# A change to a kernel

A Trainium2 kernel in raw Bass. Each change is traced through the code before it is run; then its result is given, and at the end why.

## The inputs

The reference program's inputs, by name, type and shape:

~~~text
L0_attn_x: float32 [8, 512, 128]
L0_attn_Wq: float32 [1024, 128]
L0_attn_Wk: float32 [1024, 128]
L0_attn_Wv: float32 [1024, 128]
L0_attn_Wo: float32 [128, 1024]
L0_attn_bo: float32 [128]
L0_attn_q_scale: float32 [16, 1, 64]
L0_attn_k_scale: float32 [16, 1, 64]
L0_ffn_proj_w: float32 [8, 128]
L0_ffn_proj_b: float32 [8]
L0_ffn_expert_bias: float32 [8]
L0_ffn_fc1_w: float32 [8, 256, 128]
L0_ffn_fc1_b: float32 [8, 256]
L0_ffn_fc2_w: float32 [8, 128, 256]
L0_ffn_fc2_b: float32 [8, 128]
L0_ffn_sh1_w: float32 [512, 128]
L0_ffn_sh1_b: float32 [512]
L0_ffn_sh2_w: float32 [128, 512]
L0_ffn_sh2_b: float32 [128]
L0_c: float32 [8, 128]
L0_wmod: float32 [128, 768]
~~~

## The kernel

This version passes the check below. Parts that the changes do not touch are left out, as marked.

~~~python
from contextlib import ExitStack
import concourse.bass as bass
from concourse import mybir
P = 128
ALU = mybir.AluOpType
ACT = mybir.ActivationFunctionType
AX = mybir.AxisListType
F32 = mybir.dt.float32
F32R = mybir.dt.float32r
I32 = mybir.dt.int32
U32 = mybir.dt.uint32
LN_EPS = 1e-5
# ... lines 13 to 15 left out
EXPERTS_PER_TOKEN = 2
CAP_NUM, CAP_DEN = 5, 4
# ... lines 18 to 38 left out
def adaln_attention_moe(nc, x, Wq, Wk, Wv, Wo, bo, q_scale, k_scale, proj_w, proj_b, expert_bias,
                        fc1_w, fc1_b, fc2_w, fc2_b, sh1_w, sh1_b, sh2_w, sh2_b, c, wmod, out):
    B, N, C = x.shape
    H, DH = q_scale.shape[0], q_scale.shape[2]
    E, EH = fc1_b.shape
    SH = sh1_b.shape[0]
    NT = N // P
    HP = H // 2
    TT = B * NT
    T = B * N
    CAP = -(-(-(-T * EXPERTS_PER_TOKEN // E)) * CAP_NUM // CAP_DEN)
# ... lines 50 to 53 left out
    with ExitStack() as whole:
        whole.enter_context(nc.allow_non_contiguous_dma(reason="a few small vectors go on partitions"))
        def alloc(scope):
            def sb(name, shape, dt=F32):
                return scope.enter_context(nc.sbuf_tensor(name, shape, dt))
            def pb(name, shape=(P, 512)):
                return scope.enter_context(nc.psum_tensor(name, list(shape), F32))
            def sem(name):
                return scope.enter_context(nc.semaphore(name))
            return sb, pb, sem
        sb, pb, sem = alloc(whole)
        x1_all = sb("x1_all", [P, TT, C])
        h2_all = sb("h2_all", [P, T])
        z_all = sb("z_all", [P, TT, E])
        ident = sb("ident", [P, P])
# ... lines 69 to 73 left out
        bank = [pb(f"bank{i}") for i in range(3)]
        T2 = pb("T2", (P, 2, 512))
# ... lines 76 to 81 left out
        TILES = SH // P + E * (EH // P)
        SHT = SH // P
# ... lines 84 to 86 left out
        beyond_raw = free[:, 2 * TILES * P:]
        gate_rows = free[:, 0:E * N].rearrange("p (e n) -> p e n", e=E)
# ... lines 89 to 103 left out
        with ExitStack() as scope:
# ... lines 105 to 155 left out
            def ln_rows(act, b, count):
                act.wait_ge(shift_done, count + 1)
                after(act, hlnT_ready, count)
                for t in range(NT):
                    last = nc.scalar.activation(h_ln[:, t], tile_of(b, t), ACT.Identity, scale=rstd[:, t:t + 1],
                                                bias=ln_shift[:, t:t + 1])
                last.then_inc(hln_done, 1)
            with ExitStack() as scope0:
# ... lines 164 to 187 left out
                with nc.Block() as block:
# ... lines 189 to 208 left out
                    def _(pool):
                        nc.gpsimd.memset(ident[:], 0.0).then_inc(s_ident, 1)
                        pool.wait_ge(s_ident, 1)
                        nc.gpsimd.affine_select(out=ident[:], in_=ident[:], compare_op=ALU.not_equal, fill=1.0,
                                                base=0, pattern=[[-1, P]], channel_multiplier=1).then_inc(s_ident, 1)
# ... lines 214 to 218 left out
                    def _(pe):
                        pe.wait_ge(s_ident, 2)
                        for n in range(4):
                            pe.wait_ge(s_w[n], 16)
                            for half in range(2):
                                for r in range(4):
                                    chunk = 4 * half + r
                                    src = raw[:, n, chunk] if n < 3 else raw_o[:, chunk * P:(chunk + 1) * P]
                                    last = nc.tensor.transpose(bank[2 * n + half][:, r * P:(r + 1) * P], src, ident[:])
# ... lines 228 to 230 left out
                        for v in range(6):
                            last = nc.tensor.matmul(bank[0][:, v * B:(v + 1) * B], wmod_sb[:, v * C:(v + 1) * C],
# ... lines 233 to 316 left out
            S_BANK, O_BANK, PJ_BANK = bank[0:3], bank[5], bank[6]
            FRONT_BANKS = bank[0:7] + bank[0:1]
            XT_BANK = M_BANK = bank[7]
# ... lines 320 to 390 left out
            with nc.Block() as block:
# ... lines 392 to 400 left out
                def _(pe):
# ... lines 402 to 412 left out
                    def transpose_q(w, hp, free):
                        pe.wait_ge(qn_done, 2 * w + 1)
                        after(pe, *free)
                        for t in range(NT):
                            last = nc.tensor.transpose(XT_BANK[:, t * P:(t + 1) * P], qkv[:, hp % 4, t, 0:P], ident[:])
                        last.then_inc(qt_ready, 1)
                    def transpose_k(w, hp):
                        pe.wait_ge(qn_done, 2 * w + 2)
                        pe.wait_ge(ql_done, w + 1)
                        for t in range(NT):
                            last = nc.tensor.transpose(XT_BANK[:, t * P:(t + 1) * P], qkv[:, hp % 4, t, P:2 * P], ident[:])
                        last.then_inc(kt_ready, 1)
                    def scores(u, hp, pair):
# ... lines 426 to 431 left out
                        for q, k in ((QH, KH), (QH, KL), (QL, KH)):
                            for head in range(2):
                                rows = slice(head * DH, (head + 1) * DH)
                                last = nc.tensor.matmul(s_bank(hp, 2 * pair + head)[:], own[rows, q, toks], own[rows, k],
# ... lines 436 to 438 left out
                    def transpose_probs(u, pair):
                        pe.wait_ge(p_done, S_TILES * u + 2 * pair + 2)
                        before, count = ((t_act, 0), (t_dve, 1), (t_act, 1), (t_dve, 2))[pair]
                        after(pe, before, 2 * u + count)
                        pe.nop(nofuse=True)
                        for head in range(2):
                            for j in range(NT):
                                for half in range(2):
                                    rows = slice(half * DH, (half + 1) * DH)
                                    at = (NT * head + j) * DH
                                    last = nc.tensor.transpose(T2[:, half, at:at + DH],
# ... lines 450 to 452 left out
                    def inverse_rows(u, *free):
# ... lines 454 to 456 left out
                        for t in range(NT):
                            last = nc.tensor.transpose(XT_BANK[:, t * P:(t + 1) * P],
                                                       inv_wide[:, t].rearrange("p h d -> p (h d)"), ident[:])
                        last.then_inc(r_ready, 1)
                    def weigh_values(u, hp, j):
# ... lines 462 to 465 left out
                        for head in range(2):
                            rows = slice(head * DH, (head + 1) * DH)
                            cols = slice(2 * P + head * DH, 2 * P + (head + 1) * DH)
                            last = nc.tensor.matmul(O_BANK[rows, :], qkv[:, hp % 4, j, cols],
# ... lines 470 to 472 left out
                    def project_out(b, k, *free):
# ... lines 474 to 476 left out
                        for hp in (2 * k, 2 * k + 1):
                            nc.tensor.matmul(M_BANK[:], wo_h[:, hp], oT_h[:, hp], start=(hp == 2 * k), stop=False)
                            nc.tensor.matmul(M_BANK[:], wo_l[:, hp], oT_h[:, hp], start=False, stop=False)
                            last = nc.tensor.matmul(M_BANK[:], wo_h[:, hp], oT_l[:, hp], start=False, stop=(hp == 2 * k + 1))
                        last.then_inc(y_ready, 1)
                    def transpose_y(b, *free):
# ... lines 483 to 485 left out
                        for t in range(NT):
                            last = nc.tensor.transpose(M_BANK[:, t * P:(t + 1) * P], m_out[:, t * P:(t + 1) * P], ident[:])
                        last.then_inc(yT_ready, 1)
                    def transpose_ln(nth, *free):
# ... lines 490 to 492 left out
                        for t in range(NT):
                            last = nc.tensor.transpose(M_BANK[:, t * P:(t + 1) * P], h_ln[:, t], ident[:])
                        last.then_inc(hlnT_ready, 1)
                    def router(b, *free):
# ... lines 497 to 499 left out
                        for t in range(NT):
                            last = nc.tensor.matmul(M_BANK[:, t * E:(t + 1) * E], m_out[:, t * P:(t + 1) * P], projT[:],
# ... lines 502 to 526 left out
                    def slot(b, hp, main=True):
                        u = HP * b + hp
                        earlier = units_before(b, hp)
# ... lines 530 to 571 left out
                def _(act):
# ... lines 573 to 587 left out
                    def exponentials(u, hp, i):
# ... lines 589 to 592 left out
                        nc.scalar.activation(probs[:, i % 4], s_bank(hp, i)[:], ACT.Exp, bias=neg_max[:, i:i + 1],
                                             accum_out=row_sum[:, hp % 2, i:i + 1]).then_inc(p_done, 1)
# ... lines 595 to 620 left out
                    def slot(b, hp, main=True):
                        u = HP * b + hp
                        earlier = units_before(b, hp)
# ... lines 624 to 674 left out
                def _(dve):
# ... lines 676 to 712 left out
                    def take_mod(dst, cols, b, done, free):
                        after(dve, *free)
                        for k, v in enumerate(cols):
                            last = nc.vector.tensor_copy(dst[:, k:k + 1], modT[:, v, bass.ts(b, 1)])
# ... lines 717 to 725 left out
                    def add_y(b, k):
# ... lines 727 to 731 left out
                        nc.vector.scalar_tensor_tensor(out=m_out[:], in0=M_BANK[:], scalar=mod2[:, 0:1], in1=m_out[:],
                                                       op0=ALU.mult, op1=ALU.add).then_inc(y_more, 1)
                    def residual(b):
                        dve.wait_ge(yT_ready, b + 1)
                        rows = x1_all[:, bass.ts(b, NT)]
                        nc.vector.tensor_tensor(rows, M_BANK[:].rearrange("p (t c) -> p t c", t=NT), rows,
                                                ALU.add).then_inc(x1_done, 1)
                    def logits(b):
                        dve.wait_ge(z_ready, b + 1)
                        rows = z_all[:, bass.ts(b, NT)]
                        nc.vector.tensor_tensor(rows, M_BANK[:, 0:NT * E].rearrange("p (t e) -> p t e", t=NT),
                                                projb_row[:].unsqueeze(1).to_broadcast([P, NT, E]), ALU.add).then_inc(z_done, 1)
# ... lines 744 to 769 left out
                    def slot(b, hp, main=True):
                        u = HP * b + hp
                        earlier = units_before(b, hp)
# ... lines 773 to 823 left out
                def _(pool):
                    def square_projection(w, hp, t):
# ... lines 826 to 829 left out
                        nc.gpsimd.tensor_tensor(sq[:, t], qk, qk, ALU.mult).then_inc(sq_done, 1)
                    def normalise_qk(w, hp):
# ... lines 832 to 835 left out
                        for part in range(2):
                            rows = qkv[:, hp % 4, :, part * P:(part + 1) * P].rearrange("p t (n d) -> p t n d", d=DH)
                            by = scale[:, :, 2 * part:2 * part + 2].unsqueeze(3).to_broadcast([P, NT, 2, DH])
                            nc.gpsimd.tensor_tensor(rows, rows, by, ALU.mult).then_inc(qn_done, 1)
                    def widen(u, hp):
# ... lines 841 to 843 left out
                        nc.gpsimd.tensor_tensor(inv_wide[:], src.unsqueeze(3).to_broadcast([P, NT, 2, DH]),
                                                c1.unsqueeze(2).unsqueeze(3).to_broadcast([P, NT, 2, DH]),
                                                ALU.mult).then_inc(wide_done, 1)
                    def split_o(u, hp):
                        pool.wait_ge(o_done, u + 1)
                        nc.gpsimd.tensor_tensor(oT_h[:, hp % HP], oT[:], c1.to_broadcast([P, N]), ALU.mult).then_inc(oh_done, 1)
                        pool.wait_ge(oh_done, u + 1)
                        nc.gpsimd.tensor_tensor(oT_l[:, hp % HP], oT[:], oT_h[:, hp % HP].bitcast(F32),
                                                ALU.subtract).then_inc(ol_done, 1)
                    def slot(b, hp, main=True):
                        u = HP * b + hp
                        earlier = units_before(b, hp)
                        if earlier >= 1:
# ... lines 857 to 866 left out
                        if earlier >= 2 and not split_late:
# ... lines 868 to 871 left out
                        if earlier >= 2 and split_late:
# ... lines 873 to 885 left out
                    for q in range(H2_EARLY, H2_MID):
                        low_h2(pool, q)
                    inverse_std(pool, h2_nth(LAST))
                    for q in range(H2_MID, B - 1):
# ... lines 890 to 911 stand in the diff
                s_bias = sem("s_bias")
                s_zero = sem("s_zero")
                s_wt = sem("s_wt2")
                s_wh = sem("s_wh2")
                s_wl = sem("s_wl2")
                s_sig = sem("s_sig")
                rt = sem("rt")
# ... lines 919 to 929 stand in the diff
                lo2_done = sem("lo2_done")
                down2_done = sem("down2_done")
                shared_kept = sem("shared_kept")
                def rt_tile(name, shape=(P, TT, E), dt=F32):
                    return sb(name, list(shape), dt)
                prob = rt_tile("prob")
                t1 = rt_tile("t1")
                t2 = rt_tile("t2")
                top1 = rt_tile("top1")
                top2 = rt_tile("top2")
                m1 = rt_tile("m1", (P, TT))
                m2 = rt_tile("m2", (P, TT))
# ... lines 942 to 981 stand in the diff
                    with engine.Fori(1, B) as c:
                        chunk(c)
                def first_chunk(c):
                    return isinstance(c, int) and c == 0
                with nc.Block() as block:
                    @block.sync
                    def _(sp):
                        sp.dma_start(up_bias[:, 0:SHT], sh1_b.rearrange("(r p) -> p r", p=P)).then_inc(s_bias, 16)
                        sp.dma_start(up_bias[:, SHT:], fc1_b.rearrange("e (r p) -> p (e r)", p=P)).then_inc(s_bias, 16)
                        sp.wait_ge(s_zero, 1)
                        sp.dma_start(b2_pad[0:E, :], fc2_b).then_inc(s_bias, 16)
                        sp.wait_ge(s_bias, 48)
                    @block.gpsimd
                    def _(pool):
                        nc.gpsimd.memset(b2_pad[:], 0.0).then_inc(s_zero, 1)
# ... lines 997 to 1004 stand in the diff
                            nc.gpsimd.tensor_tensor(dst, full, hi.bitcast(F32), ALU.subtract).then_inc(s_wl, 1)
                        def chunk(c):
                            for k in range(SHT):
                                n = SHT * c + k
                                pool.wait_ge(hi2_done, n + 1)
                                nc.gpsimd.tensor_tensor(hid_l[:, k], act_out[:, k], hid_h[:, k].bitcast(F32),
                                                        ALU.subtract).then_inc(lo2_done, 1)
# ... lines 1012 to 1014 left out
                        nc.gpsimd.memset(gate_cols[:], 0.0).then_inc(cols_zero, 1)
                        chunks(pool, chunk)
                    @block.tensor
                    def _(pe):
                        def transpose_weights(j):
# ... lines 1020 to 1023 left out
                                pe.wait_ge(s_down, 16)
                            after(pe, s_wh, 2 * (j - 3))
                            raw = weight_group(j)[3]
                            for r in range(4):
                                last = nc.tensor.transpose(bank[j % 4][:, r * P:(r + 1) * P], raw[:, r], ident[:])
# ... lines 1029 to 1036 stand in the diff
                                pe.wait_ge(s_h2l, c + 1)
                            cols = bass.ts(c, N)
                            nc.tensor.matmul(H2_BANK[k % 2][:], up_h[:, k], h2_h[:, cols], start=True, stop=False)
                            nc.tensor.matmul(H2_BANK[k % 2][:], up_l[:, k], h2_h[:, cols], start=False, stop=False)
                            nc.tensor.matmul(H2_BANK[k % 2][:], up_h[:, k], h2_l[:, cols], start=False,
                                             stop=True).then_inc(up2_ready, 1)
                        def down(c, k):
                            if k == 0:
                                after(pe, shared_kept, c)
                            pe.wait_ge(lo2_done, SHT * c + k + 1)
                            nc.tensor.matmul(Y2_BANK[:], down_h[:, k], hid_h[:, k], start=(k == 0), stop=False)
                            nc.tensor.matmul(Y2_BANK[:], down_l[:, k], hid_h[:, k], start=False, stop=False)
                            nc.tensor.matmul(Y2_BANK[:], down_h[:, k], hid_l[:, k], start=False,
                                             stop=(k == SHT - 1)).then_inc(down2_done, 1)
                        def chunk(c):
                            for k in range(SHT):
                                if k % 2 == 0 and not (isinstance(c, int) and SHT * c // 2 + k // 2 >= SEARCHES):
                                    count(SHT // 2 * c + k // 2)
                                up(c, k)
                                if k >= LAG2:
                                    down(c, k - LAG2)
                                elif not first_chunk(c):
                                    down(c - 1, SHT + k - LAG2)
                        for j in range(GROUPS):
# ... lines 1061 to 1084 stand in the diff
                        def high_group(j):
                            act.wait_ge(s_wt, j + 1)
                            after(act, s_wl, j - 1)
                            _, hi, full, _ = weight_group(j)
                            nc.scalar.activation(full, bank[j % 4][:], ACT.Copy).then_inc(s_wh, 1)
                            nc.scalar.activation(hi, bank[j % 4][:], ACT.Copy).then_inc(s_wh, 1)
                        def keep(c):
                            act.wait_ge(down2_done, SHT * (c + 1))
                            nc.scalar.activation(shared[:, bass.ts(c, N)], Y2_BANK[:], ACT.Copy).then_inc(shared_kept, 1)
                        def chunk(c):
                            for k in range(SHT):
                                n = SHT * c + k
                                if k == LAG2 and not first_chunk(c):
# ... lines 1098 to 1104 left out
                                nc.scalar.activation(hid_h[:, k], act_out[:, k], ACT.Copy).then_inc(hi2_done, 1)
                        high_h2(B - 1)
                        for j in range(GROUPS):
                            high_group(j)
                        act.wait_ge(s_bias, 48)
# ... lines 1110 to 1118 stand in the diff
                        def link(instruction, wait=True):
                            steps[0] += 1
                            instruction.then_inc(rt, 1)
                            if wait:
# ... lines 1123 to 1134 stand in the diff
                        link(nc.vector.reciprocal(t1[:], t1[:]))
                        link(nc.vector.tensor_tensor(t1[:], t1[:], ebias_row[:].unsqueeze(1).to_broadcast([P, TT, E]), ALU.add))
                        link(nc.vector.tensor_scalar(t1[:], t1[:], CLIP, None, ALU.max))
                        link(nc.vector.reduce_max(m1[:], t1[:], AX.X))
                        link(nc.vector.reciprocal(m1[:], m1[:]))
                        link(nc.vector.tensor_tensor(t1[:], t1[:], spread(m1), ALU.mult))
                        link(nc.vector.reduce_sum(m1[:], t1[:], AX.X))
                        link(nc.vector.reciprocal(m1[:], m1[:]))
                        link(nc.vector.tensor_tensor(prob[:], t1[:], spread(m1), ALU.mult))
                        def first_max(values, best, choice):
                            link(nc.vector.reduce_max(best[:], values[:], AX.X))
                            link(nc.vector.tensor_tensor(t2[:], values[:], spread(best), ALU.is_equal))
                            link(nc.vector.tensor_tensor(t2[:], t2[:], rev_all, ALU.mult))
                            link(nc.vector.reduce_max(den[:], t2[:], AX.X))
                            link(nc.vector.tensor_tensor(choice[:], rev_all, spread(den), ALU.is_equal))
                        first_max(prob, m1, top1)
                        link(nc.vector.scalar_tensor_tensor(out=t1[:], in0=top1[:], scalar=-2.0, in1=prob[:],
                                                            op0=ALU.mult, op1=ALU.add))
                        first_max(t1, m2, top2)
                        link(nc.vector.tensor_tensor(den[:], m1[:], m2[:], ALU.add))
                        link(nc.vector.tensor_scalar(den[:], den[:], CLIP, None, ALU.max))
                        link(nc.vector.reciprocal(den[:], den[:]))
                        link(nc.vector.tensor_tensor(w1[:], m1[:], den[:], ALU.mult), wait=False)
# ... lines 1158 to 1219 stand in the diff
            gated = sb("gated", [P, 4, N])
            mod3 = sb("mod3", [P, 2])
            H_BANK, Y_BANK, Z_BANK = bank[0:4], bank[4], bank[6]
            gT2_out = sem("gT2_out")
            gT2_in = sem("gT2_in")
            rows_in = [sem(f"rows_in{e}") for e in range(E)]
# ... lines 1226 to 1238 left out
            def over_all(engine, batch):
                batch(0)
                with engine.Fori(1, B) as b:
# ... lines 1242 to 1244 left out
            with nc.Block() as block:
                @block.sync
                def _(sp):
                    def store(b):
                        sp.wait_ge(out_done, b + 1)
                        sp.dma_start(out_tok[bass.ds(b, 1)].rearrange("o p t c -> p (o t) c"),
# ... lines 1251 to 1269 stand in the diff
                    with sp.Fori(2, B) as b:
                        batch(b)
                    store(B - 2)
                    store(B - 1)
                    sp.wait_ge(stored, 16 * B)
                @block.tensor
                def _(pe):
                    def up(b, k):
                        after(pe, gelu_done, ET * b + k - 3)
                        cols = bass.ts(b, N)
                        o, w = H_BANK[k % 4][:], SHT + k
# ... lines 1281 to 1283 left out
                    def down(b, k):
                        if k == 0:
                            after(pe, ysum_done, b)
                            if none_before(b):
                                pe.wait_ge(gT2_in, 16)
                            nc.tensor.matmul(Y_BANK[:], b2_pad[:], gate_cols[:, bass.ts(b, N)], start=True, stop=False)
                        pe.wait_ge((lo_even, lo_odd)[k % 2], ET // 2 * b + k // 2 + 1)
                        w = SHT + k
# ... lines 1292 to 1295 left out
                    def back_to_tokens(b):
                        pe.wait_ge(yc_done, b + 1)
                        after(pe, out_done, b)
                        for t in range(NT):
                            last = nc.tensor.transpose(Z_BANK[:, t * P:(t + 1) * P], yT[:, t * P:(t + 1) * P], ident[:])
                        last.then_inc(z3_ready, 1)
# ... lines 1302 to 1317 left out
                def _(act):
                    def high(b, k):
# ... lines 1320 to 1322 left out
                        nc.scalar.activation(hid_h[:, k % 4], gated[:, k % 4], ACT.Copy).then_inc(hi_done, 1)
# ... lines 1324 to 1329 left out
                    def batch(b):
                        for k in range(ET):
# ... lines 1332 to 1334 left out
                            nc.scalar.activation(act_out[:, k % 4], H_BANK[k % 4][:], ACT.Gelu,
                                                 bias=up_bias[:, SHT + k:SHT + k + 1]).then_inc(gelu_done, 1)
# ... lines 1337 to 1346 left out
                def _(dve):
                    def low(b, k):
                        dve.wait_ge(hi_done, ET * b + k + 1)
                        nc.vector.tensor_tensor(hid_l[:, k % 4], gated[:, k % 4], hid_h[:, k % 4].bitcast(F32),
                                                ALU.subtract).then_inc(lo_odd, 1)
                    def add_shared(b):
                        dve.wait_ge(down_done, ET * (b + 1))
                        after(dve, yc_done, b)
                        nc.vector.tensor_tensor(y_sum[:], Y_BANK[:], shared[:, bass.ts(b, N)], ALU.add).then_inc(ysum_done, 1)
                    def take_mod3(b):
                        after(dve, yc_done, b)
                        for j, v in enumerate((GB, GB_B2)):
                            last = nc.vector.tensor_copy(mod3[:, j:j + 1], modT[:, v, bass.ts(b, 1)])
                        last.then_inc(mod3_done, 1)
                    def add_residual(b):
                        dve.wait_ge(z3_ready, b + 1)
                        rows = x1_all[:, bass.ts(b, NT)]
                        nc.vector.tensor_tensor(rows, Z_BANK[:].rearrange("p (t c) -> p t c", t=NT), rows,
                                                ALU.add).then_inc(out_done, 1)
                    def batch(b):
                        for k in range(ET):
                            n = ET * b + k
                            if k % 2 == 0:
                                dve.wait_ge(rows_in[k // 2], 16 * (b + 1))
# ... lines 1371 to 1374 left out
                            nc.vector.tensor_tensor(gated[:, k % 4], gate_rows[:, k // 2], act_out[:, k % 4],
                                                    ALU.mult).then_inc(gated_done, 1)
# ... lines 1377 to 1390 left out
                def _(pool):
                    def batch(b):
                        for k in range(0, ET, 2):
                            pool.wait_ge(hi_done, ET * b + k + 1)
                            nc.gpsimd.tensor_tensor(hid_l[:, k % 4], gated[:, k % 4], hid_h[:, k % 4].bitcast(F32),
                                                    ALU.subtract).then_inc(lo_even, 1)
# ... lines 1397 to 1416 left out
~~~

## The check

Each version is built for the chip and then run in the instruction-level simulator with its race detector on. The run must end, and the outputs must be finite and agree with the reference within bounds. A version can fail by a data race, a semaphore race, a deadlock, NaN or inf, wrong values, a read of memory that it has not written, or a refusal by the build. The simulator fills memory that was never written with NaN and refuses most reads of bytes that still belong to an earlier tile.

## Change 1, to the kernel above

~~~diff
--- before.py
+++ after.py
@@ -890,22 +890,24 @@
                         low_h2(pool, q)
         with ExitStack() as scope:
             sb, pb, sem = alloc(scope)
+            ROUTE = TT * E
+            SPAN = ROUTE // P
+            assert ROUTE % P == 0 and P % E == 0
             up_h = sb("up_h", [P, TILES, P], F32R)
             up_l = sb("up_l", [P, TILES, P], F32R)
             down_h = sb("down_h", [P, TILES, P], F32R)
             down_l = sb("down_l", [P, TILES, P], F32R)
             up_bias = sb("up_bias", [P, TILES])
             b2_pad = sb("b2_pad", [P, C])
-            gates = sb("gates", [P, TT, E])
-            gatesT = sb("gatesT", [P, TT * E // P, P])
+            gatesT = sb("gatesT", [P, ROUTE])
             gate_cols = sb("gate_cols", [P, T])
-            shared = sb("shared", [P, T])
+            shared = h2_all
             act_out = sb("act_out", [P, 4, N])
             hid_h = sb("hid_h", [P, 4, N], F32R)
             hid_l = sb("hid_l", [P, 4, N], F32R)
             gT2_copied = sem("gT2_copied")
             cols_zero = sem("cols_zero")
-            gate_scratch = nc.dram_tensor("gate_scratch", [TT * E, P], F32).ap()
+            gate_scratch = nc.dram_tensor("gate_scratch", [P, ROUTE], F32).ap()
             scratch_rows = gate_scratch.rearrange("(t e) k -> e t k", e=E)
             with ExitStack() as scope2:
                 sb, pb, sem = alloc(scope2)
@@ -919,11 +921,11 @@
                 consts = sem("consts")
                 count_in = sem("count_in")
                 count_out = sem("count_out")
+                routed = sem("routed")
+                turned = sem("turned")
                 thr = sem("thr")
                 fin_in = sem("fin_in")
                 fin_out = sem("fin_out")
-                gates_done = sem("gates_done")
-                gT2_ready = sem("gT2_ready")
                 up2_ready = sem("up2_ready")
                 gelu2_done = sem("gelu2_done")
                 hi2_done = sem("hi2_done")
@@ -942,40 +944,47 @@
                 den = rt_tile("den", (P, TT))
                 w1 = rt_tile("w1", (P, TT))
                 w2 = rt_tile("w2", (P, TT))
-                ranked = rt_tile("ranked", (P, E, TT))
-                above = rt_tile("above", (P, E, TT))
-                equal = rt_tile("equal", (P, E, TT))
-                before = beyond_raw[:, 3 * E * TT:4 * E * TT].rearrange("p (e t) -> p e t", e=E)
-                not_first = t2[:].rearrange("p t e -> p (t e)").rearrange("p (e t) -> p e t", e=E)
+                ranked = rt_tile("ranked", (P, SPAN, P))
+                weight = rt_tile("weight", (P, SPAN, P))
                 gelu_warm = sb("gelu_warm", [P, 1])
                 rev = rt_tile("rev", (P, E))
                 rev_i = rt_tile("rev_i", (P, E), I32)
-                ones = rt_tile("ones", (P, P))
+                ones = rt_tile("ones", (P, ROUTE))
+                apart = rt_tile("apart", (P, P), I32)
+                same = rt_tile("same", (P, P))
                 earlier = rt_tile("earlier", (P, P))
-                thr_u = rt_tile("thr_u", (P, E), U32)
-                digit = rt_tile("digit", (P, 3, E))
-                next_digit = rt_tile("next_digit", (P, 3, E))
-                digit_u = rt_tile("digit_u", (P, 3, E), U32)
-                less_u = rt_tile("less_u", (P, 3, E), U32)
-                cand_u = rt_tile("cand_u", (P, 3, E), U32)
-                at_least = beyond_raw[:, 0:3 * E * TT].rearrange("p (j e t) -> p j e t", j=3, e=E)
-                enough = rt_tile("enough", (P, 3, E))
-                inc_u = rt_tile("inc_u", (P, E), U32)
-                part_count = rt_tile("part_count", (P, 3, E))
-                room = rt_tile("room", (P, E))
+                rankedT = rt_tile("rankedT", (P, ROUTE))
+                passed = rt_tile("passed", (P, ROUTE))
+                equal = rt_tile("equal", (P, ROUTE))
+                run = rt_tile("run", (P, ROUTE))
+                cand_u = rt_tile("cand_u", (P, 3), U32)
+                inc_u = rt_tile("inc_u", (P, 1), U32)
+                digit_u = rt_tile("digit_u", (P, 3), U32)
+                part_count = rt_tile("part_count", (P, 3))
+                enough = rt_tile("enough", (P, 3))
+                digit = rt_tile("digit", (P, 3))
+                in_part = rt_tile("in_part", (P, 2))
+                room = rt_tile("room", (P, 1))
                 BITS = 30
                 SEARCHES = BITS // 2
                 assert SHT % 2 == 0 and SHT * (B - 1) // 2 <= SEARCHES <= SHT * B // 2
-                def by_expert(tile):
-                    return tile[:].rearrange("p t e -> p e t")
+                TOP = 2 * (SEARCHES - 1)
+                assert TOP + 2 == BITS
+                def by_place(tile):
+                    return tile[:].rearrange("p h (t e) -> p t h e", e=E)
+                def in_pairs(tile):
+                    return tile[:].rearrange("p (t h) e -> p t h e", h=SPAN)
                 def weight_group(j):
                     low, high, raw = (up_l, up_h, raw_up) if j % 2 == 0 else (down_l, down_h, raw_down)
                     k = 4 * (j // 2)
                     flat = [w[:, k:k + 4].rearrange("p r c -> p (r c)") for w in (low, high)]
                     return flat[0], flat[1], act_out[:, j % 2], raw[:, k:k + 4]
                 GROUPS = 2 * TILES // 4
-                LAG2 = 2
-                FIN_BANKS, COUNT_BANK = bank[4:7], bank[7]
+                LAG2 = 3
+                TURN_BANK, FIN_BANK, STATE_BANK, COUNT_BANK = bank[4:8]
+                rankedT_ps, probT_ps = TURN_BANK[:, 0:ROUTE], TURN_BANK[:, ROUTE:2 * ROUTE]
+                thr_u, less_u = STATE_BANK[:, 0:1].bitcast(U32), STATE_BANK[:, 4:7].bitcast(U32)
+                digits = STATE_BANK[:, 8:9]
                 H2_BANK, Y2_BANK = bank[0:2], bank[2]
                 def chunks(engine, chunk):
                     chunk(0)
@@ -997,8 +1006,9 @@
                         nc.gpsimd.iota(rev_i[:], pattern=[[-1, E]], base=E, channel_multiplier=0).then_inc(consts, 1)
                         nc.gpsimd.memset(ones[:], 1.0).then_inc(consts, 1)
                         pool.wait_ge(consts, 2)
-                        nc.gpsimd.affine_select(out=earlier[:], in_=ones[:], compare_op=ALU.is_gt, fill=0.0,
+                        nc.gpsimd.affine_select(out=earlier[:], in_=ones[:, 0:P], compare_op=ALU.is_gt, fill=0.0,
                                                 base=0, pattern=[[1, P]], channel_multiplier=-1).then_inc(consts, 1)
+                        nc.gpsimd.iota(apart[:], pattern=[[1, P]], base=P, channel_multiplier=-1).then_inc(consts, 1)
                         def split_group(j):
                             pool.wait_ge(s_wh, 2 * j + 2)
                             dst, hi, full, _ = weight_group(j)
@@ -1029,8 +1039,12 @@
                             last.then_inc(s_wt, 1)
                         def count(m):
                             pe.wait_ge(count_in, m + 1)
-                            nc.tensor.matmul(COUNT_BANK[:, 0:3 * E], ones[:], part_count[:].rearrange("p j e -> p (j e)"),
-                                             start=True, stop=True).then_inc(count_out, 1)
+                            nc.tensor.matmul(COUNT_BANK[:, 0:3], same[:], part_count[:], start=True,
+                                             stop=True).then_inc(count_out, 1)
+                        def turn(out, tile):
+                            for h in range(SPAN):
+                                last = nc.tensor.transpose(out[:, h * P:(h + 1) * P], tile[:, h], ident[:])
+                            last.then_inc(turned, 1)
                         def up(c, k):
                             after(pe, gelu2_done, SHT * c + k - 1)
                             if k == 0:
@@ -1061,24 +1075,18 @@
                             transpose_weights(j)
                         pe.wait_ge(s_wh, 2 * GROUPS)
                         pe.wait_ge(s_wl, GROUPS)
-                        pe.wait_ge(consts, 3)
+                        pe.wait_ge(routed, 1)
+                        turn(rankedT_ps, ranked)
+                        turn(probT_ps, weight)
                         chunk(0)
                         with pe.Fori(1, B - 1) as c:
                             chunk(c)
                         chunk(B - 1)
                         pe.wait_ge(fin_in, 1)
-                        nc.tensor.matmul(FIN_BANKS[2][:, 0:E], ones[:], part_count[:, 0], start=True, stop=True).then_inc(fin_out, 1)
-                        nc.tensor.matmul(FIN_BANKS[1][:, 0:E * TT], ones[:], equal[:].rearrange("p e t -> p (e t)"),
-                                         start=True, stop=True).then_inc(fin_out, 1)
-                        nc.tensor.matmul(FIN_BANKS[0][:, 0:E * TT], earlier[:], equal[:].rearrange("p e t -> p (e t)"),
-                                         start=True, stop=True).then_inc(fin_out, 1)
+                        nc.tensor.matmul(FIN_BANK[:, 0:2], same[:], in_part[:], start=True, stop=True)
+                        nc.tensor.matmul(FIN_BANK[:, 2:4], earlier[:], in_part[:], start=True, stop=True).then_inc(fin_out, 1)
                         for k in range(SHT - LAG2, SHT):
                             down(B - 1, k)
-                        pe.wait_ge(gates_done, 1)
-                        for h in range(TT * E // P):
-                            last = nc.tensor.transpose(COUNT_BANK[:, h * P:(h + 1) * P],
-                                                       gates[:].rearrange("p t e -> p (t e)")[:, h * P:(h + 1) * P], ident[:])
-                        last.then_inc(gT2_ready, 1)
                     @block.scalar
                     def _(act):
                         nc.scalar.activation(t1[:], z_all[:], ACT.Exp, scale=-1.0).then_inc(s_sig, 1)
@@ -1110,9 +1118,6 @@
                         nc.scalar.activation(gelu_warm[:], up_bias[:, 0:1], ACT.Gelu)
                         chunks(act, chunk)
                         keep(B - 1)
-                        act.wait_ge(gT2_ready, 1)
-                        nc.scalar.activation(gatesT[:].rearrange("p h k -> p (h k)"), COUNT_BANK[:, 0:TT * E],
-                                             ACT.Copy).then_inc(gT2_copied, 1)
                     @block.vector
                     def _(dve):
                         steps = [0]
@@ -1123,12 +1128,17 @@
                                 dve.wait_ge(rt, steps[0])
                         def spread(row):
                             return row[:].unsqueeze(2).to_broadcast([P, TT, E])
-                        link(nc.vector.memset(thr_u[:], 0))
                         for j in range(3):
-                            link(nc.vector.memset(digit[:, j], float((j + 1) * 2 ** (BITS - 2))))
+                            link(nc.vector.memset(digit[:, j:j + 1], float((j + 1) * 2 ** TOP)), wait=(j == 2))
                         link(nc.vector.tensor_copy(cand_u[:], digit[:]))
-                        dve.wait_ge(consts, 3)
+                        link(nc.vector.tensor_scalar(digit_u[:], cand_u[:], 2, None, ALU.logical_shift_right))
+                        link(nc.vector.tensor_copy(less_u, digit_u[:]))
+                        link(nc.vector.memset(thr_u, 0))
+                        dve.wait_ge(consts, 4)
                         link(nc.vector.tensor_copy(rev[:], rev_i[:]))
+                        link(nc.vector.tensor_scalar(apart[:], apart[:], E - 1, None, ALU.bitwise_and))
+                        link(nc.vector.tensor_scalar(same[:], apart[:], 0.0, None, ALU.is_equal))
+                        link(nc.vector.tensor_tensor(earlier[:], earlier[:], same[:], ALU.mult))
                         rev_all = rev[:].unsqueeze(1).to_broadcast([P, TT, E])
                         dve.wait_ge(s_sig, 1)
                         link(nc.vector.tensor_scalar(t1[:], t1[:], 1.0, None, ALU.add))
@@ -1158,62 +1168,46 @@
                         link(nc.vector.tensor_tensor(w2[:], m2[:], den[:], ALU.mult))
                         link(nc.vector.tensor_tensor(t1[:], top1[:], spread(w1), ALU.mult), wait=False)
                         link(nc.vector.tensor_tensor(t2[:], top2[:], spread(w2), ALU.mult))
-                        link(nc.vector.tensor_tensor(prob[:], t1[:], t2[:], ALU.add))
-                        link(nc.vector.tensor_tensor(t1[:], top1[:], top2[:], ALU.add))
-                        link(nc.vector.scalar_tensor_tensor(out=ranked[:], in0=by_expert(t1), scalar=-1.0,
-                                                            in1=by_expert(prob), op0=ALU.add, op1=ALU.add))
+                        link(nc.vector.tensor_tensor(by_place(weight), in_pairs(t1), in_pairs(t2), ALU.add))
+                        link(nc.vector.scalar_tensor_tensor(out=t1[:], in0=top1[:], scalar=-1.0, in1=top2[:],
+                                                            op0=ALU.add, op1=ALU.add))
+                        nc.vector.tensor_tensor(by_place(ranked), in_pairs(t1), by_place(weight), ALU.add).then_inc(routed, 1)
+                        dve.wait_ge(turned, 2)
+                        link(nc.vector.tensor_copy(rankedT[:], rankedT_ps))
                         def search(m):
-                            nc.vector.tensor_tensor(at_least, ranked[:].unsqueeze(1).to_broadcast([P, 3, E, TT]),
-                                                    cand_u[:].bitcast(F32).unsqueeze(3).to_broadcast([P, 3, E, TT]),
-                                                    ALU.is_ge).then_inc(thr, 1)
-                            dve.wait_ge(thr, 8 * m + 1)
-                            nc.vector.reduce_sum(part_count[:], at_least, AX.X).then_inc(count_in, 1)
-                            nc.vector.tensor_scalar(next_digit[:], digit[:], 0.25, None, ALU.mult).then_inc(thr, 1)
-                            dve.wait_ge(thr, 8 * m + 2)
-                            nc.vector.tensor_copy(digit_u[:], next_digit[:]).then_inc(thr, 1)
-                            dve.wait_ge(thr, 8 * m + 3)
-                            nc.vector.tensor_tensor(less_u[:], thr_u[:].unsqueeze(1).to_broadcast([P, 3, E]), digit_u[:],
-                                                    ALU.bitwise_or).then_inc(thr, 1)
+                            for j in range(3):
+                                last = nc.vector.tensor_scalar((passed, equal, run)[j][:], rankedT[:], cand_u[:, j:j + 1].bitcast(F32), None,
+                                                               ALU.is_ge, ALU.add, accum_out=part_count[:, j:j + 1])
+                            last.then_inc(count_in, 1)
                             dve.wait_ge(count_out, m + 1)
-                            nc.vector.scalar_tensor_tensor(out=enough[:],
-                                                           in0=COUNT_BANK[:, 0:3 * E].rearrange("p (j e) -> p j e", j=3),
-                                                           scalar=float(CAP), in1=digit[:],
-                                                           op0=ALU.is_ge, op1=ALU.mult).then_inc(thr, 1)
-                            dve.wait_ge(thr, 8 * m + 5)
-                            nc.vector.reduce_max(inc_u[:], enough[:].rearrange("p j e -> p e j"), AX.X).then_inc(thr, 1)
-                            dve.wait_ge(thr, 8 * m + 6)
-                            nc.vector.tensor_tensor(cand_u[:], less_u[:], inc_u[:].unsqueeze(1).to_broadcast([P, 3, E]),
-                                                    ALU.bitwise_or).then_inc(thr, 1)
-                            nc.vector.tensor_tensor(thr_u[:], thr_u[:], inc_u[:], ALU.bitwise_or)
-                            nc.vector.tensor_scalar(digit[:], digit[:], 0.25, None, ALU.mult).then_inc(thr, 1)
-                            dve.wait_ge(thr, 8 * m + 8)
-                        for m in range(SHT // 2):
+                            nc.vector.tensor_scalar(enough[:], COUNT_BANK[:, 0:3], float(CAP), None, ALU.is_ge, ALU.add,
+                                                    accum_out=digits).then_inc(thr, 1)
+                            dve.wait_ge(thr, 5 * m + 1)
+                            nc.vector.tensor_scalar(inc_u[:], digits, float(2 ** (TOP - 2 * m)), None,
+                                                    ALU.mult).then_inc(thr, 1)
+                            dve.wait_ge(thr, 5 * m + 2)
+                            if m < SEARCHES - 1:
+                                nc.vector.tensor_tensor(cand_u[:], less_u, inc_u[:].to_broadcast([P, 3]), ALU.bitwise_or)
+                            nc.vector.tensor_tensor(thr_u, thr_u, inc_u[:], ALU.bitwise_or).then_inc(thr, 1)
+                            nc.vector.tensor_scalar(digit_u[:], digit_u[:], 2, None, ALU.logical_shift_right).then_inc(thr, 1)
+                            dve.wait_ge(thr, 5 * m + 4)
+                            nc.vector.tensor_tensor(less_u, thr_u.to_broadcast([P, 3]), digit_u[:], ALU.bitwise_or).then_inc(thr, 1)
+                            dve.wait_ge(thr, 5 * m + 5)
+                        for m in range(SEARCHES):
                             search(m)
-                        with dve.Fori(1, B - 1) as c:
-                            for k in range(SHT // 2):
-                                search(SHT // 2 * c + k)
-                        for m in range(SHT * (B - 1) // 2, SEARCHES):
-                            search(m)
-                        thr_all = thr_u[:].bitcast(F32).unsqueeze(2).to_broadcast([P, E, TT])
-                        link(nc.vector.tensor_tensor(above[:], ranked[:], thr_all, ALU.is_gt), wait=False)
-                        link(nc.vector.tensor_tensor(equal[:], ranked[:], thr_all, ALU.is_equal))
-                        link(nc.vector.memset(not_first, 1.0))
-                        link(nc.vector.memset(not_first[:, :, 0:1], 0.0))
-                        nc.vector.reduce_sum(part_count[:, 0], above[:], AX.X).then_inc(fin_in, 1)
-                        dve.wait_ge(fin_out, 3)
-                        link(nc.vector.tensor_scalar(room[:], FIN_BANKS[2][:, 0:E], -1.0, float(CAP), ALU.mult, ALU.add), wait=False)
-                        link(nc.vector.tensor_copy(before, FIN_BANKS[1][:, 0:E * TT].rearrange("p (e t) -> p e t", e=E)))
-                        link(nc.vector.tensor_tensor_scan(t1[:].rearrange("p t e -> p (t e)"),
-                                                          not_first.rearrange("p e t -> p (e t)"),
-                                                          before.rearrange("p e t -> p (e t)"), 0.0, ALU.mult, ALU.add))
-                        flat1 = t1[:].rearrange("p t e -> p (t e)").rearrange("p (e t) -> p e t", e=E)
-                        link(nc.vector.tensor_tensor(before, flat1, before, ALU.subtract))
-                        link(nc.vector.tensor_tensor(before, FIN_BANKS[0][:, 0:E * TT].rearrange("p (e t) -> p e t", e=E),
-                                                     before, ALU.add))
-                        link(nc.vector.tensor_tensor(before, before, room[:].unsqueeze(2).to_broadcast([P, E, TT]), ALU.is_lt))
-                        link(nc.vector.tensor_tensor(before, before, equal[:], ALU.mult))
-                        link(nc.vector.tensor_tensor(above[:], above[:], before, ALU.add))
-                        nc.vector.tensor_tensor(by_expert(gates), above[:], by_expert(prob), ALU.mult).then_inc(gates_done, 1)
+                        limit = thr_u.bitcast(F32)
+                        link(nc.vector.tensor_scalar(passed[:], rankedT[:], limit, None, ALU.is_gt, ALU.add,
+                                                     accum_out=in_part[:, 0:1]), wait=False)
+                        link(nc.vector.tensor_scalar(equal[:], rankedT[:], limit, None, ALU.is_equal, ALU.add,
+                                                     accum_out=in_part[:, 1:2]))
+                        nc.vector.tensor_tensor_scan(run[:], ones[:], equal[:], 0.0, ALU.mult, ALU.add).then_inc(fin_in, 1)
+                        dve.wait_ge(fin_out, 1)
+                        link(nc.vector.tensor_scalar(room[:], FIN_BANK[:, 0:1], -1.0, float(CAP), ALU.mult, ALU.add))
+                        link(nc.vector.tensor_tensor(room[:], room[:], FIN_BANK[:, 3:4], ALU.subtract))
+                        link(nc.vector.scalar_tensor_tensor(out=run[:], in0=run[:], scalar=room[:], in1=equal[:],
+                                                            op0=ALU.is_le, op1=ALU.mult))
+                        link(nc.vector.tensor_tensor(run[:], run[:], passed[:], ALU.add))
+                        nc.vector.tensor_tensor(gatesT[:], run[:], probT_ps, ALU.mult).then_inc(gT2_copied, 1)
             sb, pb, sem = alloc(scope)
             ET = TILES - SHT
             LAG = 4
@@ -1251,19 +1245,19 @@
                                      x1_all[:, bass.ts(b, NT)]).then_inc(stored, 16)
                     def load_gates(b, e):
                         after(sp, gated_done, ET * (b - 1) + 2 * (e + 1))
-                        sp.dma_start(gate_rows[:, e].rearrange("p (t k) -> p t k", t=NT),
-                                     scratch_rows[e, bass.ts(b, NT)].partition_broadcast(P)).then_inc(rows_in[e], 16)
+                        sp.dma_start(gate_rows[:, e].rearrange("p (t k) -> p t k", t=NT // SPAN),
+                                     scratch_rows[e, bass.ts(b, NT // SPAN)].partition_broadcast(P)).then_inc(rows_in[e], 16)
                     def batch(b, store_too=True):
                         for e in range(E):
                             if e == E // 2 and store_too:
                                 store(b - 2)
                             load_gates(b, e)
                     sp.wait_ge(gT2_copied, 1)
-                    sp.dma_start(gate_scratch.rearrange("(h p) k -> p h k", p=P), gatesT[:]).then_inc(gT2_out, 16)
+                    sp.dma_start(gate_scratch, gatesT[:]).then_inc(gT2_out, 16)
                     sp.wait_ge(gT2_out, 16)
                     load_gates(0, 0)
                     sp.wait_ge(cols_zero, 1)
-                    sp.dma_start(gate_cols[0:E].rearrange("e (t k) -> e t k", k=P), scratch_rows).then_inc(gT2_in, 16)
+                    sp.dma_start(gate_cols[0:E].rearrange("e (t k) -> e t k", k=ROUTE), scratch_rows).then_inc(gT2_in, 16)
                     for e in range(1, E):
                         load_gates(0, e)
                     batch(1, False)
~~~

### Trace

1. The diff in order.
 - Outer scope: `ROUTE`, `SPAN` added; `gates` dropped; `gatesT` becomes `[P, ROUTE]`; `shared = h2_all`; `gate_scratch` becomes `[P, ROUTE]`.
 - Semaphores: `routed`, `turned` replace `gates_done`, `gT2_ready`.
 - Tiles: routing tiles reshaped; `LAG2` 2 to 3; `TURN_BANK, FIN_BANK, STATE_BANK, COUNT_BANK = bank[4:8]`.
 - Pool: `ones` widened, iota `apart` makes a fourth `consts`.
 - PE: count uses `same`; two `turn` calls; two final matmuls; gate transposes removed.
 - ACT: copy of `gatesT` removed.
 - DVE: setup, search and finish rewritten.
 - Last block: DMA views of the scratch.

2. Sizes. `SHT*(B-1)//2 <= 15 <= SHT*B//2` and `hid_h[:, k]` with four slots fit SHT = 4, B = 8. `M_BANK` holds NT*P = 512 columns, so NT = 4, TT = 32. With E = 8, ROUTE = 256 and SPAN = 2; `TURN_BANK[:, ROUTE:2 * ROUTE]` ends at 512, exactly one bank. `shared` alone frees 16 KiB per partition, and the new tiles are at most 1 KiB each, so space is no concern.

3. Does `shared = h2_all` destroy h2 still needed? `keep(c)` writes columns c after `down2_done` reaches 4(c+1). Those downs follow `up(c, 0)`, which waits `s_h2l` >= c+1, so the low part of batch c exists already, and with it the high part. Matmuls read `h2_h`, `h2_l`, not `h2_all`. Their allocation is left out; under the printed names they are separate. `keep` touches only its own batch's columns. Closed as far as printed.

4. Does LAG2 = 3 overrun `hid_h`, or lock ACT and PE? In chunk c PE issues up 0, down(c-1,1), up 1, down(c-1,2), up 2, down(c-1,3), up 3, down(c,0). Slot k is rewritten after up(c,k), which follows down(c-1,k); the Trainium skill states matmuls complete in program order. ACT at k = 3 runs `keep(c-1)`, needing 4c downs, the last of them issued after up(c,2) and before up(c,3). `down(c,0)` then waits `shared_kept` c. Neither waits in a ring. The tail does downs 1, 2, 3 of batch 7, giving 32 for `keep(7)`. The left-out ACT lines 1098 to 1104 are not guessed at.

5. Are constants ready? Pool waits `consts` 2, then issues the affine_select and the iota, raising 3 and 4. DVE waits 4. `apart` = 128+i-p, lies in 1..255, masked with 7; `same` is 1 where i and p agree modulo 8. `earlier` is 1 where i > p and same expert. PE dropped its `consts` wait, but `pe.wait_ge(routed, 1)` follows DVE's linked writes of `same` and `earlier`, so both are covered.

6. Is the turned layout right? `by_place` puts token tile 2t+h, expert e at `[p, h, 8t+e]`. After transposition partition 8t+e, column 128h+p holds token 256t+128h+p. A partition has 256 consecutive tokens of one expert. `t1` = top1-1+top2 is 0 for chosen and -1 otherwise, so `ranked` keeps its old meaning. The `weight` write is linked before it is read. Two `turn` increments meet `turned` 2, and bank 4 is not written again in this block.

7. Search arithmetic. TOP = 28. First `cand_u` is (j+1)<<28; `digit_u` becomes (j+1)<<26 and `less_u` the same. Search 0: `digits` counts how many of three candidates have at least CAP, which is the digit because the counts are monotone; `inc_u` = digits * 2^28. New `cand_u` = (j+1)<<26 | inc. Then `thr_u` takes inc, `digit_u` goes to <<24, `less_u` follows. Search 7 multiplies by 2^14. At m = 12 `digit_u` reaches j+1, used by search 13 to form the candidates of search 14, whose factor is 2^0. Search 14 skips `cand_u`. The values are right.

8. Search ordering. Counted `thr` increments are enough, inc, thr_u, digit_u, less_u: five, matching 5m+1, 5m+2, 5m+4, 5m+5. `cand_u` carries none; is it read early? The next search starts after 5m+5, raised by a later instruction on the same strict FIFO. `part_count` is rewritten only after `count_out` m+1, and COUNT_BANK only after the next `count_in`. PE counts two per chunk for chunks 0 to 6, giving 14, plus m = 14 at chunk 7, k = 0; m = 15 is excluded. Fifteen on both sides, so no hang.

9. Are the PSUM operands legal? `thr_u`, `less_u`, `digits` are 4-byte, written by DVE. Each tensor_tensor has one PSUM tensor and one SBUF tensor, within the Trainium skill's limit of one PSUM tensor input. `enough` reads COUNT_BANK and puts its accumulator in STATE_BANK; `limit` is a pointer scalar, which does not count. No other engine uses bank 6 in the printed lines of this block, and every word read there was written first.

10. Finish. `in_part` columns hold above and equal counts; `fin_in` comes from the scan, after both. FIN_BANK columns 0:2 and 2:4 are two closed groups; the second start clears bits, not data, and neither accumulates later. `fin_out` 1 on the second covers the first. `room` = CAP - above - equal in earlier partitions; the inclusive scan with `is_le` admits the first `room` ties. Then `passed` is added and the result multiplied by `probT_ps`. `room` writes are linked before use as scalar.

11. Output path. `gatesT` increments `gT2_copied`, awaited by SP. `scratch_rows` is `[8, 16, 256]`; batch b takes rows 2b, 2b+1, filling 512 columns in token order, and `gate_cols` takes 16*256 = 4096. First `Y_BANK` (bank 4) use waits `gT2_in`, which descends from the last read of `probT_ps`. `gated` reuses released tiles but is written only in the next `nc.Block()`, after the one that used them has ended.

12. No fault was found. The riskiest access is `keep` writing over `h2_all`, closed by `pe.wait_ge(s_h2l, c + 1)` before the ups of that batch; next come the PSUM state words, closed by the four `thr` waits. Remaining doubt lies in the left-out alias lines and operand checks. The forecast is a pass.

Verdict before the run: it passes the check (chance of passing: 77 in 100).

### Result

The version passed the check.

## Why change 1 passed

A near version failed with a data race:

~~~text
PsumBankConflict: PSUM bank conflict (core 0): DVE READ(T2) and the earlier PE WRITE(T2) both use PSUM bank 4, partitions 0-31, and nothing orders them: the earlier instruction is PE instruction #8082 and engine DVE is only synchronized with PE instructions through #8080.
Prior Instruction I-9275 :  PE Matmult out=[dt.float32@T2_set+896:[[1024, 128], [1, 128]]] in=[dt.float32@ident_set:[[128, 128], [1, 128]], dt.float32@weight_set+128:[[256, 128], [1, 128]]] start_tensor_calc=True stop_tensor_calc=True is_transpose=True tile_size=(128, 128) tile_position=(0, 0)  update:S[turned]++1
[cut]
~~~

From that version to this one:

~~~diff
--- before.py
+++ after.py
@@ -1173,9 +1173,9 @@
                                                             op0=ALU.add, op1=ALU.add))
                         nc.vector.tensor_tensor(by_place(ranked), in_pairs(t1), by_place(weight), ALU.add).then_inc(routed, 1)
-                        dve.wait_ge(turned, 1)
+                        dve.wait_ge(turned, 2)
                         link(nc.vector.tensor_copy(rankedT[:], rankedT_ps))
                         def search(m):
                             for j in range(3):
-                                last = nc.vector.tensor_scalar(passed[:], rankedT[:], cand_u[:, j:j + 1].bitcast(F32), None,
+                                last = nc.vector.tensor_scalar((passed, equal, run)[j][:], rankedT[:], cand_u[:, j:j + 1].bitcast(F32), None,
                                                                ALU.is_ge, ALU.add, accum_out=part_count[:, j:j + 1])
                             last.then_inc(count_in, 1)
~~~

`rankedT_ps` and `probT_ps` are columns 0:ROUTE and ROUTE:2 * ROUTE of one bank, `TURN_BANK`. PE fills them by `turn(rankedT_ps, ranked)` and then `turn(probT_ps, weight)`, each raising `turned` once on its last transpose. DVE first needs only the first half, yet a bank conflict is judged by bank and quadrant, not by column: the Trainium skill's PSUM page says two engines on one bank and quadrant at once raise an error even at disjoint columns. `dve.wait_ge(turned, 2)` therefore has to cover a transpose whose data the next copy does not read.

The near version waited for `turned` 1. The message names PE #8082, reading `weight_set+128` and raising `turned`, so it is the last transpose of the second turn; DVE was ordered only through #8080, the first turn's last. The unnamed reader is likely `nc.vector.tensor_copy(rankedT[:], rankedT_ps)`. Rule and message agree.

The other differing line spreads three search outputs over `passed`, `equal` and `run`, where the near version wrote `passed` three times with no wait between. The message shows nothing of this; alone it was not run. On a chip the near version's overlap would be the skill page's collision: not run.

The trace in hindsight. The forecast was right. Step 6 decided it with "two `turn` increments meet `turned` 2, and bank 4 is not written again", and step 2 noted that both halves fill one bank; neither said that a wait of 1 would cover the read data and still collide. Step 12 ranked `keep` and the PSUM state words as riskiest instead. The three separate search outputs were not examined.

E = 8, SHT = 4 and B = 8 in step 2 are inferred; the message's row of 256 in `weight_set` confirms only ROUTE. Steps 3 and 4 leaned on left-out lines (the allocation of `h2_h`, the ACT chunk body). The pass settles those doubts for the simulator only.

To carry over: when two results of separately signalled PE writes are packed into one PSUM bank and quadrant, check that another engine's first read of either half waits for the last PE write to that bank and quadrant, not just for the half it reads, unless that write itself waits for the read.
